# A change to a kernel

A Trainium2 kernel in raw Bass. Each change is traced through the code before it is run; then its result is given, and at the end why.

## The inputs

From the reference program:

~~~python
kernel_name = 'mk_adj_resnorm_d1_adj_r2_e8f7cf'
~~~

The reference program's inputs, by name, type and shape:

~~~text
x: float32 [32, 256, 384]
adj: float32 [32, 256, 256]
L0_gnn_wq: float32 [384, 384]
L0_gnn_bq: float32 [384]
L0_gnn_wk: float32 [384, 384]
L0_gnn_bk: float32 [384]
L0_gnn_wv: float32 [384, 384]
L0_gnn_bv: float32 [384]
L0_gnn_wo: float32 [384, 384]
L0_gnn_bo: float32 [384]
L0_gnn_w1: float32 [384, 1536]
L0_gnn_b1: float32 [1536]
L0_gnn_w2: float32 [1536, 384]
L0_gnn_b2: float32 [384]
L0_gnn_alpha1: float32 [384]
L0_gnn_gamma1: float32 [384]
L0_gnn_alpha2: float32 [384]
L0_gnn_gamma2: float32 [384]
~~~

## The kernel

This version passes the check below. Parts that the changes do not touch are left out, as marked.

~~~python
from contextlib import ExitStack
import concourse.bass as bass
from concourse import mybir
F32 = mybir.dt.float32
F32R = mybir.dt.float32r
ALU = mybir.AluOpType
ACT = mybir.ActivationFunctionType
P = 128
RMS_EPS = 1e-6
LN_EPS = 1e-5
def resnorm_kernel(nc, x, x_t, adj, wq, bq, wk, bk, wv, bv, wo, bo, w1, b1, w2, b2,
                   alpha1, gamma1, alpha2, gamma2, out):
    B, N, D = x.shape
    F = w1.shape[1]
    H = 8
    DH = D // H
    NPAIR = H // 2
    PW = 64 + DH
    KT = D // P
    FT = F // P
    BPB = 2
    TB = BPB * N
    NT = TB // P
    QT = N // P
    NBLK = B // BPB
    STEPS = H * BPB
    T_LAG, C_LAG = 3, 4
    LAST = STEPS + C_LAG
    TAIL = 14
    SLOTS = T_LAG + 1
    SCALE = float(DH) ** -0.5
    QK0, VP, QKP = 2, NT, 2 * (NPAIR - 1)
    PROJ = QK0 + VP + QKP
    PARTS = (3, 3, 1, 2, 1, 2, 1, 2, 1, 2, 1, 1, 1, 1, 1, 1)
# ... lines 35 to 39 left out
    with ExitStack() as ctx:
        cursor = [nc.sbuf_base + (-nc.sbuf_base) % 64]
        def put(name, shape, dt=F32, at=None):
            size = 4
            for n in shape[1:]:
                size *= n
            if at is None:
                at = cursor[0]
                cursor[0] += size + (-size) % 32
            return nc.alloc_sbuf_tensor_at(name, shape, dt, offset=at)
        def sem(name):
            return ctx.enter_context(nc.semaphore(name))
        wq_h, wq_l, wk_h, wk_l = [put(n, [P, KT, NPAIR * PW], F32R) for n in ("wq_h", "wq_l", "wk_h", "wk_l")]
        wv_h, wv_l = put("wv_h", [P, KT, D], F32R), put("wv_l", [P, KT, D], F32R)
        wo_h, wo_l = put("wo_h", [P, NPAIR, D], F32R), put("wo_l", [P, NPAIR, D], F32R)
# ... lines 55 to 61 left out
        mhalf = put("mhalf", [P, 1])
        nmax, rsum, rrec = [put(n, [P, STEPS * QT]) for n in ("nmax", "rsum", "rrec")]
        ss1, ms1, r1 = [put(n, [P, NT]) for n in ("ss1", "ms1", "r1")]
# ... lines 65 to 68 left out
        xt_h, xt_l, xt_raw = [], [], []
# ... lines 70 to 91 left out
        EARLY = 3
        LATE = 2 * D
        stage = [put(f"stage{n}", [P, KT * D], at=over_ctx + n * KT * D * 4) for n in range(EARLY)]
# ... lines 95 to 97 left out
        psum = ctx.enter_context(nc.psum_tensor("psum", [P, 8, 512], F32))
        PROJ_BANK, SCORE_BANK, PT_BANK, CTX_BANK = (0, 1), (2, 3), (4, 5), (6, 7)
        WO_BANK = (2, 3, 4, 5)
# ... lines 101 to 104 left out
        NCHUNK = EARLY + WO_CHUNKS + W1_CHUNKS + W2_CHUNKS
        w_in = [sem(f"w_in{n}") for n in range(NCHUNK)]
        const_in = sem("const_in")
        xt_in = [sem(f"xt_in{k}") for k in range(KT)]
        adj_in = sem("adj_in")
        x_in = [sem(f"x_in{t}") for t in range(NT)]
        xg_in = [sem(f"xg_in{t}") for t in range(2)]
        out_dma = [sem(f"out_dma{t}") for t in range(NT)]
        dve_past, pool_past = sem("dve_past"), sem("pool_past")
        zero_done = sem("zero_done")
        const_done = sem("const_done")
        ident_done = sem("ident_done")
        scaled = sem("scaled")
        wh_done = sem("wh_done")
        wl_done = sem("wl_done")
        proj_done = sem("proj_done")
        sc_done = sem("sc_done")
        pt_done = sem("pt_done")
        av_done = sem("av_done")
        wo_done = sem("wo_done")
# ... lines 125 to 139 left out
        max_done = sem("max_done")
        rec_done = sem("rec_done")
        pt_lo = sem("pt_lo")
# ... lines 143 to 153 left out
        xt_done = sem("xt_done")
        xt_hi = sem("xt_hi")
# ... lines 156 to 165 left out
        rstd_done = sem("rstd_done")
        def since(eng, semaphore, count):
            if not (isinstance(count, int) and count <= 0):
                eng.wait_ge(semaphore, count)
        def parts_at(s):
            if s >= STEPS:
                return []
            n = sum(PARTS[:s])
            return [(1 + m // (2 * KT), m // KT % 2, m % KT) for m in range(n, n + PARTS[s])]
        def projected_before(s):
            return [(p, which) for p, which, k in parts_at(s - 1) if k == KT - 1] if s > 0 else []
        chunks = [("wq", 0), ("wk", 0), ("wv", 0)] + [("wo", n) for n in range(WO_CHUNKS)] \
            + [("w1", n) for n in range(W1_CHUNKS)] + [("w2", n) for n in range(W2_CHUNKS)]
        WO_WHOLE = EARLY + WO_CHUNKS
        W1_WHOLE = [WO_WHOLE + (k + 1) * (F // LATE) for k in range(KT)]
        W2_WHOLE = [W1_WHOLE[-1] + n + 1 for n in range(W2_CHUNKS)]
        def stage_of(c):
            return stage[c if c < EARLY else EARLY + (c - EARLY) % 2]
        def chunk_at(s):
            c = EARLY + s - 1
            return c if s >= 1 and c < NCHUNK else None
        def chunk_parts(c):
            name, n = chunks[c]
            s = stage_of(c)
            if name in ("wq", "wk"):
                h, l = (wq_h, wq_l) if name == "wq" else (wk_h, wk_l)
                parts = []
                for kk in range(KT):
                    for a in range(2):
                        src = s[:, kk * D:(kk + 1) * D].rearrange("p (r a d) -> p r a d", r=NPAIR, a=2)[:, :, a, :]
                        dst = [w[:, kk, :].rearrange("p (r c) -> p r c", r=NPAIR)[:, :, 64 * a:64 * a + DH]
                               for w in (h, l)]
                        parts.append((src, *dst))
                return parts
            if name == "wv":
                return [(s[:, 0:KT * D].rearrange("p (k n) -> p k n", k=KT), wv_h[:, :, :], wv_l[:, :, :])]
            if name == "wo":
                v = s[:, :].rearrange("p (r n) -> p r n", r=2)
                return [(v[64 * a:64 * a + DH], *[w[64 * a:64 * a + DH, 2 * n:2 * n + 2, :] for w in (wo_h, wo_l)])
                        for a in range(2)]
            if name == "w1":
                k, m = divmod(n * LATE, F)
                return [(s[:, :], w1_h[:, k, m:m + LATE], w1_l[:, k, m:m + LATE])]
            v = s[:, :].rearrange("p (g n) -> p g n", g=2)
            return [(v, w2_h[:, 2 * n:2 * n + 2, :], w2_l[:, 2 * n:2 * n + 2, :])]
        pair_biases = [(bq, nbq), (bk, bkc), (bv, bvc)]
        NCONST = 2 * len(pair_biases) + 2 + 6
        block = ctx.enter_context(nc.Block())
        @block.sync
        def _(sp):
            def load_chunk(c):
                name, n = chunks[c]
                s = stage_of(c)
                if c >= EARLY + 2:
                    sp.wait_ge(wl_done, c - 1)
                if name in ("wq", "wk", "wv"):
                    w = {"wq": wq, "wk": wk, "wv": wv}[name]
                    sp.dma_start(s[:, 0:KT * D].rearrange("p (k n) -> p k n", k=KT),
                                 w.rearrange("(k p) n -> p k n", p=P)).then_inc(w_in[c], 16)
                elif name == "wo":
                    v = s[:, :].rearrange("p (r n) -> p r n", r=2)
                    src = wo.rearrange("(r a d) n -> a d r n", r=NPAIR, a=2)
                    for a in range(2):
                        sp.dma_start(v[64 * a:64 * a + DH], src[a, :, 2 * n:2 * n + 2, :]).then_inc(w_in[c], 16)
                elif name == "w1":
                    k, m = divmod(n * LATE, F)
                    sp.dma_start(s[:, :], w1[k * P:(k + 1) * P, m:m + LATE]).then_inc(w_in[c], 16)
                else:
                    sp.dma_start(s[:, :].rearrange("p (g n) -> p g n", g=2),
                                 w2[2 * n * P:2 * (n + 1) * P, :].rearrange("(g p) n -> p g n", p=P)
                                 ).then_inc(w_in[c], 16)
            def load_xt(i, odd, k):
                sp.dma_start(xt_raw[odd][:, k, :], x_t[k * P:(k + 1) * P, bass.ds(i * TB, TB)])\
                    .then_inc(xt_in[k], 16)
            def load_adj(i):
                sp.dma_start(nadj[:, :, :], adj_v[:, bass.ds(i * NT, NT), :]).then_inc(adj_in, 16)
            def load_x(dst, i, t, arrived):
                sp.dma_start(dst, xf[bass.ds(i * TB + t * P, P), :]).then_inc(arrived, 16)
            def loads_and_stores(i, odd, tail=True, more=True):
                if more:
                    since(sp, proj_done, i * PROJ)
                    for k in range(KT):
                        sp.wait_ge(xt_done, i * KT + k + 1)
                        load_xt(i + 1, 1 - odd, k)
                if tail:
                    j = i - 1
                    for t in range(2):
                        sp.wait_ge(w_done, j * NT + t + 1)
                        load_x(xg[:, t, :], j, t + 2, xg_in[t])
                    for t in range(NT):
                        sp.wait_ge(out_done, j * NT + t + 1)
                        sp.dma_start(outf[bass.ds(j * TB + t * P, P), :], x1[:, t, :]).then_inc(out_dma[t], 16)
                else:
                    for c in range(EARLY, NCHUNK):
                        load_chunk(c)
                    sp.wait_ge(wl_done, NCHUNK)
                for t in range(NT):
                    since(sp, out_dma[t], i * 16)
                    load_x(x1[:, t, :], i, t, x_in[t])
                if more:
                    sp.wait_ge(max_done, i * (STEPS * QT) + STEPS * QT)
                    load_adj(i + 1)
                for t in range(2):
                    since(sp, w_done, i * NT - NT + t + 3)
                    load_x(xg[:, t, :], i, t, xg_in[t])
            load_chunk(0)
            for k in range(KT):
                load_xt(0, 0, k)
            load_chunk(1)
            load_chunk(2)
            sp.wait_ge(zero_done, 1)
            for dram, tile in pair_biases:
                src = dram.rearrange("(r a d) -> a d r", r=NPAIR, a=2)
                for a in range(2):
                    sp.dma_start(tile[64 * a:64 * a + DH, :], src[a], allow_slow_non_contiguous=True).then_inc(const_in, 16)
            sp.dma_start(g1c[:, :], gamma1.rearrange("(k p) -> p k", p=P), allow_slow_non_contiguous=True).then_inc(const_in, 16)
            sp.dma_start(hb1[:, :], b1.rearrange("(f p) -> p f", p=P), allow_slow_non_contiguous=True).then_inc(const_in, 16)
            for tile, dram in ((bo_bc, bo), (gb2_bc, gamma1), (a1_bc, alpha1), (a2_bc, alpha2),
                               (g2_bc, gamma2), (junk, b2)):
                sp.dma_start(tile[:, :], dram.partition_broadcast(P)).then_inc(const_in, 16)
            load_adj(0)
            loads_and_stores(0, 0, tail=False)
# ... lines 288 to 292 left out
            for t in range(2):
                sp.wait_ge(w_done, j * NT + t + 1)
                load_x(xg[:, t, :], j, t + 2, xg_in[t])
            for t in range(NT):
                sp.wait_ge(out_done, j * NT + t + 1)
                sp.dma_start(outf[j * TB + t * P:j * TB + (t + 1) * P, :], x1[:, t, :]).then_inc(out_dma[t], 16)
            for t in range(NT):
                sp.wait_ge(out_dma[t], 16 * NBLK)
        @block.gpsimd
        def _(pool):
            def split_xt(i, odd, k):
                pool.wait_ge(xt_in[k], i * 16 + 16)
                pool.sem_inc(pool_past, 1)
                raw, high, low = xt_raw[odd][:, k, :], xt_h[odd][:, k, :], xt_l[odd][:, k, :]
                pool.tensor_scalar(high, raw, 1.0, 0.0, ALU.mult, ALU.add).then_inc(xt_hi, 1)
                pool.wait_ge(xt_hi, i * KT + k + 1)
                pool.tensor_tensor(low, raw, high.bitcast(F32), ALU.subtract).then_inc(xt_done, 1)
            def negate_adj(i):
                pool.wait_ge(adj_in, i * 16 + 16)
                pool.sem_inc(pool_past, 1)
                pool.tensor_scalar(nadj[:, :, :], nadj[:, :, :], -1.0, 0.0, ALU.mult, ALU.add).then_inc(nadj_done, 1)
            def normalise(i, s):
                pool.wait_ge(rec_done, i * STEPS + s + 1)
                pool.sem_inc(pool_past, 1)
                for q in range(QT):
                    c = s * QT + q
                    last = pool.tensor_scalar(prob[:, s % SLOTS, q * N:(q + 1) * N], prob[:, s % SLOTS, q * N:(q + 1) * N],
                                              rrec[:, c:c + 1], 0.0, ALU.mult, ALU.add)
                last.then_inc(prob_done, 1)
            def add_bo(i, t):
                pool.wait_ge(x_in[t], i * 16 + 16)
                pool.tensor_tensor(x1[:, t, :], x1[:, t, :], bo_bc[:, :], ALU.add).then_inc(x_done, 1)
            def add_xg(j, t):
                pool.wait_ge(xg_in[t % 2], j * 32 + 16 * (t // 2) + 16)
                pool.tensor_tensor(xg[:, t % 2, :], xg[:, t % 2, :], g2_bc[:, :], ALU.add).then_inc(xg_done, 1)
            def rsqrt_mean(sums, mean, root, t, eps, mean_done, root_done, count):
                pool.sem_inc(pool_past, 1)
                pool.tensor_scalar(mean[:, t:t + 1], sums[:, t:t + 1], 1.0 / D, eps, ALU.mult, ALU.add)\
                    .then_inc(mean_done, 1)
                pool.wait_ge(mean_done, count)
                pool.tensor_tensor(root[:, t:t + 1], mean[:, t:t + 1], mhalf[:, 0:1], ALU.pow).then_inc(root_done, 1)
            def norm1_root(i, t):
                pool.wait_ge(sq1_done, i * NT + t + 1)
                rsqrt_mean(ss1, ms1, r1, t, RMS_EPS, ms1_done, r1_done, i * NT + t + 1)
            def add_b2(i, t):
                pool.wait_ge(x1t_done, i * KT + KT)
                pool.tensor_tensor(x1[:, t, :], x1[:, t, :], gb2_bc[:, :], ALU.add).then_inc(x1b_done, 1)
            def norm2_root(j, t):
                pool.wait_ge(sq2_done, j * NT + t + 1)
                rsqrt_mean(ss2, ms2, r2, t, RMS_EPS, ms2_done, r2_done, j * NT + t + 1)
            def layer_mean(j, t):
                pool.wait_ge(w_done, j * NT + t + 1)
                pool.sem_inc(pool_past, 1)
                pool.tensor_scalar(nmean[:, t:t + 1], sw[:, t:t + 1], -1.0 / D, 0.0, ALU.mult, ALU.add)\
                    .then_inc(nmean_done, 1)
            def layer_root(j, t):
                pool.wait_ge(var_done, j * NT + t + 1)
                rsqrt_mean(sv, msv, rstd, t, LN_EPS, msv_done, rstd_done, j * NT + t + 1)
            def tail_step(j, s):
                if s == 0:
                    for t in range(NT):
                        norm2_root(j, t)
                for t in range(NT):
                    if s == (2, 3, 6, 7)[t]:
                        layer_mean(j, t)
                    if s == (5, 6, 9, 10)[t]:
                        layer_root(j, t)
                if s in (4, 5):
                    add_xg(j, s - 2)
            def work(i, odd, tail=True, more=True):
                for s in range(STEPS):
                    if tail:
                        tail_step(i - 1, s)
                    normalise(i, s)
                    if more and s in (6, 8, 9):
                        split_xt(i + 1, 1 - odd, (6, 8, 9).index(s))
                for t in range(NT):
                    add_bo(i, t)
                for t in range(NT):
                    norm1_root(i, t)
                for t in range(NT):
                    add_b2(i, t)
                if more:
                    negate_adj(i + 1)
                for t in range(2):
                    add_xg(i, t)
            pool.memset(ident[:, :], 0.0).then_inc(ident_done, 1)
            pool.memset(mhalf[:, :], -0.5)
            pool.wait_ge(ident_done, 1)
            pool.affine_select(out=ident[:, :], in_=ident[:, :], compare_op=ALU.not_equal, fill=1.0, base=0,
                               pattern=[[-1, P]], channel_multiplier=1).then_inc(ident_done, 1)
            pool.wait_ge(w_in[0], 16)
            pool.tensor_scalar(stage[0][:, 0:KT * D], stage[0][:, 0:KT * D], -SCALE, 0.0, ALU.mult, ALU.add)\
                .then_inc(scaled, 1)
            for k in range(KT):
                split_xt(0, 0, k)
            pool.wait_ge(const_in, 16 * NCONST)
            pool.tensor_scalar(nbq[:, :], nbq[:, :], -SCALE, 0.0, ALU.mult, ALU.add)
            pool.tensor_scalar(hb1[:, :], hb1[:, :], 0.5, 0.0, ALU.mult, ALU.add)
            pool.tensor_tensor(gb2_bc[:, :], gb2_bc[:, :], junk[:, :], ALU.add).then_inc(const_done, 1)
            negate_adj(0)
            work(0, 0, tail=False)
# ... lines 395 to 398 left out
            for s in range(TAIL):
                tail_step(NBLK - 1, s)
        @block.scalar
        def _(act):
            def weights_high(c):
                act.wait_ge(w_in[c], 32 if chunks[c][0] == "wo" else 16)
                if c == 0:
                    act.wait_ge(scaled, 1)
                for staged, high, _ in chunk_parts(c):
                    last = act.activation(high, staged, ACT.Copy)
                last.then_inc(wh_done, 1)
            def proj_high(n, bank, dst, bias=None):
                act.wait_ge(proj_done, n + 1)
                src = psum[0:dst.shape[0], bank, 0:dst.shape[1]]
                if bias is None:
                    act.activation(dst, src, ACT.Copy).then_inc(proj_h, 1)
                else:
                    act.activation(dst, src, ACT.Identity, bias=bias).then_inc(proj_h, 1)
            def qk_high(i, p, which):
                n = i * PROJ + (which if p == 0 else QK0 + VP + 2 * (p - 1) + which)
                since(act, sc_done, i * STEPS + 4 * (p - 1))
                proj_high(n, PROJ_BANK[which], (qh, kh)[which][p % 2][0:PW, :], (nbq, bkc)[which][0:PW, p:p + 1])
            def v_high(i, t):
                since(act, av_done, i * STEPS)
                proj_high(i * PROJ + QK0 + t, PROJ_BANK[t % 2], v_h[:, t, :])
            def exponentials(i, s):
                for q in range(QT):
                    c = s * QT + q
                    act.wait_ge(max_done, i * (STEPS * QT) + c + 1)
                    part = prob[:, s % SLOTS, q * N:(q + 1) * N]
                    act.activation(part, part, ACT.Exp, bias=nmax[:, c:c + 1], scale=-1.0,
                                   accum_out=rsum[:, c:c + 1]).then_inc(exp_done, 1)
            def pt_high(i, s):
                act.wait_ge(pt_done, i * STEPS + s + 1)
                since(act, av_done, i * STEPS + s - 1)
                act.activation(pt_h[:, s % 2, :], psum[:, PT_BANK[s % 2], :], ACT.Copy).then_inc(pt_hi, 1)
            def ctx_high(i, hd):
                p, a = hd // 2, hd % 2
                m = 64 if a == 0 else DH
                act.wait_ge(av_done, i * STEPS + 2 * hd + 2)
                act.activation(ctx_h[64 * a:64 * a + m, p, :], psum[0:m, CTX_BANK[hd % 2], :], ACT.Identity,
                               bias=bvc[64 * a:64 * a + m, p:p + 1]).then_inc(ctx_hi, 1)
            def square1(i, t):
                act.wait_ge(t1_done, i * NT + t + 1)
                act.activation(psum[:, WO_BANK[t], 0:D], x1[:, t, :], ACT.Square,
                               accum_out=ss1[:, t:t + 1]).then_inc(sq1_done, 1)
            def x1t_high(i, k):
                act.wait_ge(x1t_done, i * KT + k + 1)
                act.activation(x1t_h[:, k, :], psum[:, X1T_BANK[k], :], ACT.Identity,
                               bias=g1c[:, k:k + 1]).then_inc(x1t_hi, 1)
            def silu_terms(i, f):
                act.wait_ge(f1_done, i * FT + f + 1)
                if f >= 2:
                    act.wait_ge(g_lo, i * FT + f - 1)
                src = psum[:, F1_BANK[f % 2], :]
                act.activation(tnh[:, f % 2, :], src, ACT.Tanh, bias=hb1[:, f:f + 1], scale=0.5)
                act.activation(sil[:, f % 2, :], src, ACT.Identity, bias=hb1[:, f:f + 1], scale=0.5)\
                    .then_inc(tz_done, 1)
            def hidden_high(i, f):
                act.wait_ge(g_done, i * FT + f + 1)
                if f >= 4:
                    act.wait_ge(f2_step, i * 8 + f - 3)
                act.activation(g_h[:, f % 4, :], sil[:, f % 2, :], ACT.Copy).then_inc(g_hi, 1)
            def square2(j, t):
                act.wait_ge(z_done, j * NT + t + 1)
                act.activation(psum[:, F2_BANK[t], 0:D], x1[:, t, :], ACT.Square,
                               accum_out=ss2[:, t:t + 1]).then_inc(sq2_done, 1)
            def variance(j, t):
                act.wait_ge(nmean_done, j * NT + t + 1)
                since(act, var_done, j * NT + t)
                act.activation(junk[:, :], x1[:, t, :], ACT.Square, bias=nmean[:, t:t + 1],
                               accum_out=sv[:, t:t + 1]).then_inc(var_done, 1)
            def tail_step(j, s):
                if s == 0:
                    for t in range(NT):
                        square2(j, t)
                for t in range(NT):
                    if s == (6, 7, 10, 11)[t]:
                        variance(j, t)
            def work(i, odd, tail=True, more=True):
# ... lines 479 to 489 left out
                        pt_high(i, s - T_LAG)
                    if s < STEPS:
                        exponentials(i, s)
                    if not tail and chunk_at(s) is not None:
                        weights_high(chunk_at(s))
                if more:
                    for t in range(2):
                        v_high(i + 1, t)
                for t in range(NT):
                    square1(i, t)
                for k in range(KT):
                    x1t_high(i, k)
                if more:
                    for t in range(2, NT):
                        v_high(i + 1, t)
                for f in range(FT):
                    silu_terms(i, f)
                    hidden_high(i, f)
            act.wait_ge(zero_done, 1)
            for c in range(EARLY):
                weights_high(c)
            act.wait_ge(const_done, 1)
            for which in range(2):
                qk_high(0, 0, which)
            for t in range(NT):
                v_high(0, t)
            work(0, 0, tail=False)
            with act.Fori(1, NBLK - 2, 2) as i:
# ... lines 518 to 523 left out
        def _(dve):
            def low(dst, src, bias, high, done):
                if bias is None:
                    dve.tensor_tensor(dst, src, high.bitcast(F32), ALU.subtract).then_inc(done, 1)
                else:
                    dve.scalar_tensor_tensor(out=dst, in0=src, scalar=bias, in1=high.bitcast(F32),
                                             op0=ALU.add, op1=ALU.subtract).then_inc(done, 1)
            def weights_low(c):
                dve.wait_ge(wh_done, c + 1)
                for staged, high, lo in chunk_parts(c):
                    last = dve.tensor_tensor(lo, staged, high.bitcast(F32), ALU.subtract)
                last.then_inc(wl_done, 1)
            def qk_low(i, p, which):
                n = i * PROJ + (which if p == 0 else QK0 + VP + 2 * (p - 1) + which)
                dve.wait_ge(proj_h, n + 1)
                low((ql, kl)[which][p % 2][0:PW, :], psum[0:PW, PROJ_BANK[which], :],
                    (nbq, bkc)[which][0:PW, p:p + 1], (qh, kh)[which][p % 2][0:PW, :], proj_l)
            def v_low(i, t):
                dve.wait_ge(proj_h, i * PROJ + QK0 + t + 1)
                low(v_l[:, t, :], psum[:, PROJ_BANK[t % 2], 0:D], None, v_h[:, t, :], proj_l)
            def maxima(i, s):
# ... lines 545 to 550 left out
                for q in range(QT):
                    c = s * QT + q
                    dve.tensor_tensor_reduce(prob[:, s % SLOTS, q * N:(q + 1) * N],
                                             psum[:, SCORE_BANK[s % 2], q * N:(q + 1) * N],
                                             nadj[:, b * QT + q, :], 1.0, 3.0e38, ALU.add, ALU.min,
                                             nmax[:, c:c + 1]).then_inc(max_done, 1)
            def reciprocals(i, s):
                dve.wait_ge(exp_done, i * (STEPS * QT) + (s + 1) * QT)
                dve.reciprocal(rrec[:, s * QT:(s + 1) * QT], rsum[:, s * QT:(s + 1) * QT]).then_inc(rec_done, 1)
            def pt_low(i, s):
                dve.wait_ge(pt_hi, i * STEPS + s + 1)
                low(pt_l[:, s % 2, :], psum[:, PT_BANK[s % 2], :], None, pt_h[:, s % 2, :], pt_lo)
            def ctx_low(i, hd):
                p, a = hd // 2, hd % 2
                m = 64 if a == 0 else DH
                dve.wait_ge(ctx_hi, i * H + hd + 1)
                low(ctx_l[64 * a:64 * a + m, p, :], psum[0:m, CTX_BANK[hd % 2], :],
                    bvc[64 * a:64 * a + m, p:p + 1], ctx_h[64 * a:64 * a + m, p, :], ctx_lo)
            def residual1(i, t):
                dve.wait_ge(wo_done, i * NT + t + 1)
                dve.wait_ge(x_done, i * NT + t + 1)
                dve.tensor_tensor(x1[:, t, :], psum[:, WO_BANK[t], 0:D], x1[:, t, :], ALU.add).then_inc(t1_done, 1)
            def norm1(i, t):
                dve.wait_ge(r1_done, i * NT + t + 1)
                dve.scalar_tensor_tensor(out=x1[:, t, :], in0=x1[:, t, :], scalar=r1[:, t:t + 1], in1=a1_bc[:, :],
                                         op0=ALU.mult, op1=ALU.mult).then_inc(x1_done, 1)
            def x1t_low(i, k):
                dve.wait_ge(x1t_hi, i * KT + k + 1)
                low(x1t_l[:, k, :], psum[:, X1T_BANK[k], :], g1c[:, k:k + 1], x1t_h[:, k, :], x1t_lo)
            def hidden(i, f):
                dve.wait_ge(tz_done, i * FT + f + 1)
                dve.scalar_tensor_tensor(out=sil[:, f % 2, :], in0=tnh[:, f % 2, :], scalar=1.0, in1=sil[:, f % 2, :],
                                         op0=ALU.add, op1=ALU.mult).then_inc(g_done, 1)
                dve.wait_ge(g_hi, i * FT + f + 1)
                low(g_l[:, f % 4, :], sil[:, f % 2, :], None, g_h[:, f % 4, :], g_lo)
            def residual2(j, t):
                dve.wait_ge(f2_done, j * NT + t + 1)
                dve.wait_ge(x1b_done, j * NT + t + 1)
                dve.tensor_tensor(x1[:, t, :], psum[:, F2_BANK[t], 0:D], x1[:, t, :], ALU.add).then_inc(z_done, 1)
            def times_alpha2(j, t):
                dve.wait_ge(sq2_done, j * NT + t + 1)
                dve.tensor_tensor(x1[:, t, :], x1[:, t, :], a2_bc[:, :], ALU.mult).then_inc(za_done, 1)
            def residual3(j, t):
                dve.wait_ge(za_done, j * NT + t + 1)
                dve.wait_ge(r2_done, j * NT + t + 1)
                dve.wait_ge(xg_done, j * NT + t + 1)
                dve.scalar_tensor_tensor(out=x1[:, t, :], in0=x1[:, t, :], scalar=r2[:, t:t + 1],
                                         in1=xg[:, t % 2, :], op0=ALU.mult, op1=ALU.add,
                                         accum_out=sw[:, t:t + 1]).then_inc(w_done, 1)
            def layer_norm(j, t):
                dve.wait_ge(rstd_done, j * NT + t + 1)
                dve.tensor_scalar(x1[:, t, :], x1[:, t, :], nmean[:, t:t + 1], rstd[:, t:t + 1],
                                  ALU.add, ALU.mult).then_inc(out_done, 1)
            def tail_step(j, s):
                if s in (1, 2):
                    times_alpha2(j, 2 * s - 2)
                    times_alpha2(j, 2 * s - 1)
                for t in range(NT):
                    if s == (3, 4, 7, 8)[t]:
                        residual3(j, t)
                    if s == (8, 9, 12, 13)[t]:
                        layer_norm(j, t)
            def work(i, odd, tail=True, more=True):
# ... lines 614 to 632 left out
                        pt_low(i, s - T_LAG)
                    if tail and s > 0:
                        tail_step(i - 1, s)
                    if not tail and chunk_at(s) is not None:
                        weights_low(chunk_at(s))
                if more:
                    for t in range(2):
                        v_low(i + 1, t)
                for t in range(NT):
                    residual1(i, t)
                    if t > 0:
                        norm1(i, t - 1)
                norm1(i, NT - 1)
                for k in range(KT):
                    x1t_low(i, k)
                if more:
                    for t in range(2, NT):
                        v_low(i + 1, t)
                for f in range(FT):
                    hidden(i, f)
            for w in (nbq, bkc, bvc):
                last = dve.memset(w[:, :], 0.0)
            for w in (wq_h, wq_l, wk_h, wk_l):
                gaps = w[:, :, :].rearrange("p k (r c) -> p (k r) c", r=NPAIR)[:, :, DH:64]
                last = dve.memset(gaps.bitcast(F32), 0.0)
            for w in (wo_h, wo_l):
                last = dve.memset(w[32:64, :, :].bitcast(F32), 0.0)
            last.then_inc(zero_done, 1)
            for c in range(EARLY):
                weights_low(c)
            for which in range(2):
                qk_low(0, 0, which)
            for t in range(NT):
                v_low(0, t)
            work(0, 0, tail=False)
            with dve.Fori(1, NBLK - 2, 2) as i:
                work(i, 1)
# ... lines 670 to 675 left out
        @block.tensor
        def _(pe):
            def three(o, ah, al, bh, bl, start=True, stop=True):
                pe.matmul(o, ah, bh, start=start, stop=False)
                pe.matmul(o, ah, bl, start=False, stop=False)
                return pe.matmul(o, al, bh, start=False, stop=stop)
            def qk_part(i, odd, p, which, k):
                n = i * PROJ + (which if p == 0 else QK0 + VP + 2 * (p - 1) + which)
                if k == 0:
                    since(pe, proj_l, n - 1)
                if p == 0:
                    pe.wait_ge(xt_done, i * KT + k + 1)
                wh, wl = ((wq_h, wq_l), (wk_h, wk_l))[which]
                cols = slice(p * PW, (p + 1) * PW)
                last = three(psum[0:PW, PROJ_BANK[which], :], wh[:, k, cols], wl[:, k, cols],
                             xt_h[odd][:, k, :], xt_l[odd][:, k, :], start=(k == 0), stop=(k == KT - 1))
                if k == KT - 1:
                    last.then_inc(proj_done, 1)
            def v_tile(i, odd, t):
                n = i * PROJ + QK0 + t
                since(pe, proj_l, n - 1)
                tok = slice(t * P, (t + 1) * P)
                for k in range(KT):
                    last = three(psum[:, PROJ_BANK[t % 2], 0:D], xt_h[odd][:, k, tok], xt_l[odd][:, k, tok],
                                 wv_h[:, k, :], wv_l[:, k, :], start=(k == 0), stop=(k == KT - 1))
                last.then_inc(proj_done, 1)
            def scores(i, s):
                p, a, b = s // 4, s // 2 % 2, s % 2
                if s % 4 == 0:
                    pe.wait_ge(proj_l, i * PROJ + (2 if p == 0 else QK0 + VP + 2 * p))
                if s >= 2:
                    pe.wait_ge(max_done, i * (STEPS * QT) + (s - 1) * QT)
                else:
                    since(pe, tz_done, i * FT)
                rows = slice(64 * a, 64 * a + DH)
                for q in range(QT):
                    qs = slice(b * N + q * P, b * N + (q + 1) * P)
                    ks = slice(b * N, (b + 1) * N)
                    last = three(psum[:, SCORE_BANK[s % 2], q * N:(q + 1) * N],
                                 qh[p % 2][rows, qs], ql[p % 2][rows, qs], kh[p % 2][rows, ks], kl[p % 2][rows, ks])
                last.then_inc(sc_done, 1)
            def transposes(i, s):
                pe.wait_ge(prob_done, i * STEPS + s + 1)
                if s >= 2:
                    pe.wait_ge(pt_lo, i * STEPS + s - 1)
                else:
                    since(pe, sq2_done, i * NT - NT + s + 1)
                for kt in range(QT):
                    for q in range(QT):
                        last = pe.transpose(psum[:, PT_BANK[s % 2], kt * N + q * P:kt * N + (q + 1) * P],
                                            prob[:, s % SLOTS, q * N + kt * P:q * N + (kt + 1) * P], ident[:, :])
                last.then_inc(pt_done, 1)
            def context(i, s):
                hd, b = s // 2, s % 2
                m = 64 if hd % 2 == 0 else DH
                if s == 0:
                    pe.wait_ge(proj_l, i * PROJ + QK0 + VP)
                if b == 0:
                    if hd >= 2:
                        pe.wait_ge(ctx_lo, i * H + hd - 1)
                    else:
                        since(pe, sq2_done, i * NT - NT + 3 + hd)
                pe.wait_ge(pt_lo, i * STEPS + s + 1)
                cols = slice(hd * DH, hd * DH + m)
                for kt in range(QT):
                    ps = slice(kt * N, (kt + 1) * N)
                    last = three(psum[0:m, CTX_BANK[hd % 2], b * N:(b + 1) * N],
                                 v_h[:, b * QT + kt, cols], v_l[:, b * QT + kt, cols],
                                 pt_h[:, s % 2, ps], pt_l[:, s % 2, ps], start=(kt == 0), stop=(kt == QT - 1))
                last.then_inc(av_done, 1)
            def out_proj(i, t):
                if t < 2:
                    pe.wait_ge(max_done, i * (STEPS * QT) + (STEPS - 1 + t) * QT)
                else:
                    pe.wait_ge(pt_lo, i * STEPS + STEPS - 3 + t)
                tok = slice(t * P, (t + 1) * P)
                for p in range(NPAIR):
                    if t == 0:
                        pe.wait_ge(ctx_lo, i * H + 2 * (p + 1))
                        pe.wait_ge(wl_done, WO_WHOLE)
                    last = three(psum[:, WO_BANK[t], 0:D], ctx_h[0:PW, p, tok], ctx_l[0:PW, p, tok],
                                 wo_h[0:PW, p, :], wo_l[0:PW, p, :], start=(p == 0), stop=(p == NPAIR - 1))
                last.then_inc(wo_done, 1)
            def x1_transposes(i, t):
                pe.wait_ge(x1_done, i * NT + t + 1)
                if t == 0:
                    pe.wait_ge(sq1_done, i * NT + 1)
                for k in range(KT):
                    last = pe.transpose(psum[:, X1T_BANK[k], t * P:(t + 1) * P],
                                        x1[:, t, k * P:(k + 1) * P], ident[:, :])
                    if t == NT - 1:
                        last.then_inc(x1t_done, 1)
            def ff1(i, f):
                if f == 0:
# ... lines 770 to 773 left out
                for k in range(KT):
                    if f == 0:
                        pe.wait_ge(x1t_lo, i * KT + k + 1)
                        pe.wait_ge(wl_done, W1_WHOLE[k])
                    last = three(psum[:, F1_BANK[f % 2], :], w1_h[:, k, fs], w1_l[:, k, fs],
                                 x1t_h[:, k, :], x1t_l[:, k, :], start=(k == 0), stop=(k == KT - 1))
                last.then_inc(f1_done, 1)
            def ff2(i, f):
                pe.wait_ge(g_lo, i * FT + f + 1)
                if f % 2 == 0:
                    pe.wait_ge(wl_done, W2_WHOLE[f // 2])
                for t in range(NT):
                    tok = slice(t * P, (t + 1) * P)
                    last = three(psum[:, F2_BANK[t], 0:D], g_h[:, f % 4, tok], g_l[:, f % 4, tok],
                                 w2_h[:, f, :], w2_l[:, f, :], start=(f == 0), stop=(f == FT - 1))
                    if f == FT - 1:
                        last.then_inc(f2_done, 1)
                if f < 8:
                    last.then_inc(f2_step, 1)
            def work(i, odd, more=True):
                for s in range(STEPS + C_LAG):
# ... lines 795 to 797 left out
                        transposes(i, s - T_LAG)
                    for p, which, k in parts_at(s):
                        if p < NPAIR:
                            qk_part(i, odd, p, which, k)
                        elif more:
                            qk_part(i + 1, 1 - odd, 0, which, k)
                    if more and s in (STEPS + 1, STEPS + 2):
                        v_tile(i + 1, 1 - odd, s - STEPS - 1)
                    if s >= C_LAG:
                        context(i, s - C_LAG)
                for t in range(NT):
                    out_proj(i, t)
                x1_transposes(i, 0)
                if more:
                    v_tile(i + 1, 1 - odd, 2)
                for t in range(1, NT):
                    x1_transposes(i, t)
                if more:
                    v_tile(i + 1, 1 - odd, 3)
                for f in range(FT + 2):
                    if f < FT:
                        ff1(i, f)
                    if f >= 2:
                        ff2(i, f - 2)
            pe.wait_ge(ident_done, 2)
            pe.wait_ge(wl_done, 2)
            for which in range(2):
                for k in range(KT):
                    qk_part(0, 0, 0, which, k)
            pe.wait_ge(wl_done, 3)
            for t in range(NT):
                v_tile(0, 0, t)
            work(0, 0)
            with pe.Fori(1, NBLK - 2, 2) as i:
                work(i, 1)
                work(i + 1, 0)
            work(NBLK - 1, 1, more=False)
_INS = ["x", "x_t", "adj"] + ["L0_gnn_" + n for n in (
    "wq", "bq", "wk", "bk", "wv", "bv", "wo", "bo", "w1", "b1", "w2", "b2", "alpha1", "gamma1", "alpha2", "gamma2")]
def kernel(**inputs):
# ... lines 838 to 846 left out
    for name in _INS:
        a = _np.ascontiguousarray(data[name])
        arrays[f"in_{name}_dram"] = a
        args.append(nc.dram_tensor(f"in_{name}_dram", a.shape, _mybir.dt.from_np(a.dtype), kind="ExternalInput").ap())
    out = nc.dram_tensor("out_0_dram", x.shape, _mybir.dt.from_np(x.dtype), kind="ExternalOutput").ap()
# ... lines 852 to 855 left out
~~~

## The check

Each version is built for the chip and then run in the instruction-level simulator with its race detector on. The run must end, and the outputs must be finite and agree with the reference within bounds. A version can fail by a data race, a semaphore race, a deadlock, NaN or inf, wrong values, a read of memory that it has not written, or a refusal by the build. The simulator fills memory that was never written with NaN and refuses most reads of bytes that still belong to an earlier tile.

## Change 1, to the kernel above

~~~diff
--- before.py
+++ after.py
@@ -114,7 +114,7 @@
         zero_done = sem("zero_done")
         const_done = sem("const_done")
         ident_done = sem("ident_done")
-        scaled = sem("scaled")
+        xt1_hi, xt1_lo = sem("xt1_hi"), sem("xt1_lo")
         wh_done = sem("wh_done")
         wl_done = sem("wl_done")
         proj_done = sem("proj_done")
@@ -190,19 +190,17 @@
             if name in ("wq", "wk"):
                 h, l = (wq_h, wq_l) if name == "wq" else (wk_h, wk_l)
                 parts = []
-                for kk in range(KT):
-                    for a in range(2):
-                        src = s[:, kk * D:(kk + 1) * D].rearrange("p (r a d) -> p r a d", r=NPAIR, a=2)[:, :, a, :]
-                        dst = [w[:, kk, :].rearrange("p (r c) -> p r c", r=NPAIR)[:, :, 64 * a:64 * a + DH]
-                               for w in (h, l)]
-                        parts.append((src, *dst))
+                for a in range(2):
+                    src = s[:, 0:KT * D].rearrange("p (r a d) -> p r a d", a=2, d=DH)[:, :, a, :]
+                    dst = [w[:, :, :].rearrange("p k (r c) -> p (k r) c", r=NPAIR)[:, :, 64 * a:64 * a + DH]
+                           for w in (h, l)]
+                    parts.append((src, *dst))
                 return parts
             if name == "wv":
                 return [(s[:, 0:KT * D].rearrange("p (k n) -> p k n", k=KT), wv_h[:, :, :], wv_l[:, :, :])]
             if name == "wo":
                 v = s[:, :].rearrange("p (r n) -> p r n", r=2)
-                return [(v[64 * a:64 * a + DH], *[w[64 * a:64 * a + DH, 2 * n:2 * n + 2, :] for w in (wo_h, wo_l)])
-                        for a in range(2)]
+                return [(v[0:PW], wo_h[0:PW, 2 * n:2 * n + 2, :], wo_l[0:PW, 2 * n:2 * n + 2, :])]
             if name == "w1":
                 k, m = divmod(n * LATE, F)
                 return [(s[:, :], w1_h[:, k, m:m + LATE], w1_l[:, k, m:m + LATE])]
@@ -268,9 +266,10 @@
                 for t in range(2):
                     since(sp, w_done, i * NT - NT + t + 3)
                     load_x(xg[:, t, :], i, t, xg_in[t])
-            load_chunk(0)
             for k in range(KT):
                 load_xt(0, 0, k)
+                if k == 0:
+                    load_chunk(0)
             load_chunk(1)
             load_chunk(2)
             sp.wait_ge(zero_done, 1)
@@ -364,8 +363,8 @@
                     if tail:
                         tail_step(i - 1, s)
                     normalise(i, s)
-                    if more and s in (6, 8, 9):
-                        split_xt(i + 1, 1 - odd, (6, 8, 9).index(s))
+                    if more and s in (5, 7, 8):
+                        split_xt(i + 1, 1 - odd, (5, 7, 8).index(s))
                 for t in range(NT):
                     add_bo(i, t)
                 for t in range(NT):
@@ -376,16 +375,16 @@
                     negate_adj(i + 1)
                 for t in range(2):
                     add_xg(i, t)
+            pool.memset(mhalf[:, :], -0.5)
             pool.memset(ident[:, :], 0.0).then_inc(ident_done, 1)
-            pool.memset(mhalf[:, :], -0.5)
             pool.wait_ge(ident_done, 1)
             pool.affine_select(out=ident[:, :], in_=ident[:, :], compare_op=ALU.not_equal, fill=1.0, base=0,
                                pattern=[[-1, P]], channel_multiplier=1).then_inc(ident_done, 1)
-            pool.wait_ge(w_in[0], 16)
-            pool.tensor_scalar(stage[0][:, 0:KT * D], stage[0][:, 0:KT * D], -SCALE, 0.0, ALU.mult, ALU.add)\
-                .then_inc(scaled, 1)
-            for k in range(KT):
-                split_xt(0, 0, k)
+            split_xt(0, 0, 0)
+            pool.wait_ge(xt1_lo, 1)
+            pool.sem_inc(xt_hi, 1)
+            pool.sem_inc(xt_done, 1)
+            split_xt(0, 0, 2)
             pool.wait_ge(const_in, 16 * NCONST)
             pool.tensor_scalar(nbq[:, :], nbq[:, :], -SCALE, 0.0, ALU.mult, ALU.add)
             pool.tensor_scalar(hb1[:, :], hb1[:, :], 0.5, 0.0, ALU.mult, ALU.add)
@@ -402,10 +401,8 @@
         def _(act):
             def weights_high(c):
                 act.wait_ge(w_in[c], 32 if chunks[c][0] == "wo" else 16)
-                if c == 0:
-                    act.wait_ge(scaled, 1)
                 for staged, high, _ in chunk_parts(c):
-                    last = act.activation(high, staged, ACT.Copy)
+                    last = act.activation(high, staged, ACT.Copy, scale=-SCALE if c == 0 else 1.0)
                 last.then_inc(wh_done, 1)
             def proj_high(n, bank, dst, bias=None):
                 act.wait_ge(proj_done, n + 1)
@@ -493,10 +490,11 @@
                     if not tail and chunk_at(s) is not None:
                         weights_high(chunk_at(s))
                 if more:
-                    for t in range(2):
-                        v_high(i + 1, t)
+                    v_high(i + 1, 0)
                 for t in range(NT):
                     square1(i, t)
+                if more:
+                    v_high(i + 1, 1)
                 for k in range(KT):
                     x1t_high(i, k)
                 if more:
@@ -505,9 +503,14 @@
                 for f in range(FT):
                     silu_terms(i, f)
                     hidden_high(i, f)
+            act.wait_ge(ident_done, 1)
+            act.activation(r1[:, 0:1], mhalf[:, 0:1], ACT.Exp)
             act.wait_ge(zero_done, 1)
             for c in range(EARLY):
                 weights_high(c)
+                if c == 0:
+                    act.wait_ge(xt_in[1], 16)
+                    act.activation(xt_h[0][:, 1, :], xt_raw[0][:, 1, :], ACT.Copy).then_inc(xt1_hi, 1)
             act.wait_ge(const_done, 1)
             for which in range(2):
                 qk_high(0, 0, which)
@@ -531,7 +534,11 @@
             def weights_low(c):
                 dve.wait_ge(wh_done, c + 1)
                 for staged, high, lo in chunk_parts(c):
-                    last = dve.tensor_tensor(lo, staged, high.bitcast(F32), ALU.subtract)
+                    if c == 0:
+                        last = dve.scalar_tensor_tensor(out=lo, in0=staged, scalar=-SCALE, in1=high.bitcast(F32),
+                                                        op0=ALU.mult, op1=ALU.subtract)
+                    else:
+                        last = dve.tensor_tensor(lo, staged, high.bitcast(F32), ALU.subtract)
                 last.then_inc(wl_done, 1)
             def qk_low(i, p, which):
                 n = i * PROJ + (which if p == 0 else QK0 + VP + 2 * (p - 1) + which)
@@ -636,12 +643,13 @@
                     if not tail and chunk_at(s) is not None:
                         weights_low(chunk_at(s))
                 if more:
-                    for t in range(2):
-                        v_low(i + 1, t)
+                    v_low(i + 1, 0)
                 for t in range(NT):
                     residual1(i, t)
                     if t > 0:
                         norm1(i, t - 1)
+                if more:
+                    v_low(i + 1, 1)
                 norm1(i, NT - 1)
                 for k in range(KT):
                     x1t_low(i, k)
@@ -655,11 +663,14 @@
             for w in (wq_h, wq_l, wk_h, wk_l):
                 gaps = w[:, :, :].rearrange("p k (r c) -> p (k r) c", r=NPAIR)[:, :, DH:64]
                 last = dve.memset(gaps.bitcast(F32), 0.0)
-            for w in (wo_h, wo_l):
-                last = dve.memset(w[32:64, :, :].bitcast(F32), 0.0)
+            for s in stage[EARLY:]:
+                last = dve.memset(s[32:64, :], 0.0)
             last.then_inc(zero_done, 1)
             for c in range(EARLY):
                 weights_low(c)
+                if c == 0:
+                    dve.wait_ge(xt1_hi, 1)
+                    low(xt_l[0][:, 1, :], xt_raw[0][:, 1, :], None, xt_h[0][:, 1, :], xt1_lo)
             for which in range(2):
                 qk_low(0, 0, which)
             for t in range(NT):
@@ -743,19 +754,21 @@
                                  v_h[:, b * QT + kt, cols], v_l[:, b * QT + kt, cols],
                                  pt_h[:, s % 2, ps], pt_l[:, s % 2, ps], start=(kt == 0), stop=(kt == QT - 1))
                 last.then_inc(av_done, 1)
-            def out_proj(i, t):
-                if t < 2:
-                    pe.wait_ge(max_done, i * (STEPS * QT) + (STEPS - 1 + t) * QT)
-                else:
-                    pe.wait_ge(pt_lo, i * STEPS + STEPS - 3 + t)
+            def out_proj(i, t, pairs):
+                if pairs[0] == 0:
+                    if t < 2:
+                        pe.wait_ge(max_done, i * (STEPS * QT) + (STEPS - 1 + t) * QT)
+                    else:
+                        pe.wait_ge(pt_lo, i * STEPS + STEPS - 3 + t)
                 tok = slice(t * P, (t + 1) * P)
-                for p in range(NPAIR):
+                for p in pairs:
                     if t == 0:
                         pe.wait_ge(ctx_lo, i * H + 2 * (p + 1))
                         pe.wait_ge(wl_done, WO_WHOLE)
                     last = three(psum[:, WO_BANK[t], 0:D], ctx_h[0:PW, p, tok], ctx_l[0:PW, p, tok],
                                  wo_h[0:PW, p, :], wo_l[0:PW, p, :], start=(p == 0), stop=(p == NPAIR - 1))
-                last.then_inc(wo_done, 1)
+                if pairs[-1] == NPAIR - 1:
+                    last.then_inc(wo_done, 1)
             def x1_transposes(i, t):
                 pe.wait_ge(x1_done, i * NT + t + 1)
                 if t == 0:
@@ -801,12 +814,19 @@
                             qk_part(i, odd, p, which, k)
                         elif more:
                             qk_part(i + 1, 1 - odd, 0, which, k)
-                    if more and s in (STEPS + 1, STEPS + 2):
-                        v_tile(i + 1, 1 - odd, s - STEPS - 1)
+                    if more and s == STEPS + 1:
+                        v_tile(i + 1, 1 - odd, 0)
+                    if s == LAST - 1:
+                        out_proj(i, 0, range(NPAIR - 1))
                     if s >= C_LAG:
                         context(i, s - C_LAG)
-                for t in range(NT):
-                    out_proj(i, t)
+                out_proj(i, 1, range(NPAIR - 1))
+                for t in range(2):
+                    out_proj(i, t, range(NPAIR - 1, NPAIR))
+                for t in range(2, NT):
+                    out_proj(i, t, range(NPAIR))
+                if more:
+                    v_tile(i + 1, 1 - odd, 1)
                 x1_transposes(i, 0)
                 if more:
                     v_tile(i + 1, 1 - odd, 2)
@@ -820,8 +840,8 @@
                     if f >= 2:
                         ff2(i, f - 2)
             pe.wait_ge(ident_done, 2)
-            pe.wait_ge(wl_done, 2)
             for which in range(2):
+                pe.wait_ge(wl_done, which + 1)
                 for k in range(KT):
                     qk_part(0, 0, 0, which, k)
             pe.wait_ge(wl_done, 3)
~~~

### Trace

1. Hunks in order.
 - Semaphores: `scaled` goes; `xt1_hi`, `xt1_lo` come.
 - `chunk_parts`: wq/wk become two parts over all k; wo becomes one part over partitions 0:PW.
 - sync: `load_xt(0,0,0)` goes before `load_chunk(0)`.
 - gpsimd: `split_xt` moves from s=6,8,9 to 5,7,8; the `mhalf` memset goes first; the scaling of stage 0 goes; the k=1 split is replaced by a wait and two `sem_inc`.
 - scalar: Copy takes `scale=-SCALE` for c=0; v_high(1) moves after square1; an Exp writes `r1[:, 0:1]`; the k=1 high part is made here.
 - vector: fused low part for c=0; v_low(1) moves; stages 3 and 4 are zeroed instead of `wo_h`/`wo_l`; the k=1 low part is made here.
 - tensor: `out_proj` splits by pairs; v_tile 1 moves after it; the first weight waits become 1 and 2.

2. Shapes. Three split steps give KT=3, so D=384, DH=48, PW=112, NPAIR=4. The wq source is 1152 = 12·2·48 elements, viewed [P,12,48] for each a. The destination `"p k (r c) -> p (k r) c"` is [P,12,112], sliced 64a:64a+48. Flat k·4+r on both sides matches the old pairs. The gap memset uses the same view.

3. Scaling. Is wq still multiplied exactly once? The high part is Copy of `scale * in`, with -SCALE. The low part is `(staged * -SCALE) - high`, written by `scalar_tensor_tensor` with an immediate, as `hidden` does with 1.0. Both read raw stage 0. The only users of `scaled` were the removed Pool increment and Scalar wait. `nbq` keeps its own scaling. High plus low gives the scaled weight.

4. wo rows 48..63. These must be zero because ctx rows 48..63 hold another head's columns. Who writes them now? Vector zeroes `s[32:64, :]` of stages 3 and 4 before `zero_done`; sync waits `zero_done` before its constant loads and later loads chunks 3 and 4 into rows 0:48 and 64:112. With two wo chunks (r=2 of four pairs), each is the first use of its stage, so rows 48..63 remain zero. Scalar has waited `zero_done`, and Copy over 0:112 writes zeros; the low part is 0-0. Chunk 5 reuses stage 3 only after `wl_done` 4. Rows 112..127 are not read. The placement of stages 3 and 4 is left out, but chunk 3 is already loaded there with no wait of its own, so an earlier tenant is not indicated.

5. Exp warm-up. Does it read written bytes? `mhalf` is memset before `ident`, whose completion raises `ident_done`; each Pool core does its share in order and completion joins all cores, so 1 covers `mhalf`. `r1[:,0:1]` is next written by Pool after `sq1_done`, raised by Scalar later in its queue. No column is left in conflict.

6. The k=1 split. Scalar waits `xt_in[1]` 16, writes `xt_h[0][:,1]`, raises `xt1_hi`; Vector waits it, writes `xt_l`, raises `xt1_lo`; Pool waits that and raises `xt_hi` and `xt_done`. Counts: `xt_hi` 1, 2, then 3 at k=2, where the wait is 3; `xt_done` 1, 2, 3. Tensor's wait for 2 reaches both writers through Pool's wait. The next DMA on `xt_in[1]` follows `xt_done` 2, hence Scalar's wait.

7. Can the bare `sem_inc(xt_done)` come before the k=0 low part completes? Pool waited `xt_hi` 1, not the low part's completion. The Trainium skill's PSUM page states that sequencer-only semaphore operations do not wait for engine completion, so in principle Tensor's wait for 1 could be met by this increment. The increment must however follow `xt1_lo`, which follows w_in[0], two wide Copies of chunk 0, vector low parts and a k=1 split, while k=0's data was requested before chunk 0. So the values hold on any ordinary timing. Whether the detector orders a Pool `sem_inc` behind the preceding Pool instruction is not shown; this remains the open risk.

8. Start-up cycle. Vector zeroes, waits wh 1, then `xt1_hi`; Scalar needs w_in[0] and xt_in[1], both issued by sync before its first wait. Pool needs `xt_in[0]`, `xt_in[2]` and `xt1_lo` before the constants. Tensor waits wl 1 for wq and 2 for wk. No cycle.

9. Earlier splits at 5,7,8. Does writing `xt_h[1-odd]` overtake block i-1's readers? Sync loads raw only after `proj_done` i·PROJ, which counts all 2+NT+6 groups of block i-1; Pool waits that load. First Tensor use is at s=10 (PARTS cumulative 18 by s=9). Closed.

10. `out_proj`. At s=19, t=0 pairs 0..2 write bank 2 after `max_done` 30, i.e. scores 14, the last in that bank. `ctx_lo` up to 6 needs context 11; Tensor has issued through 14. Context 15 then uses bank 7 while bank 2's group is open: separate zero regions. t=1 uses bank 3 after `max_done` 32. Pair 3 waits `ctx_lo` 8, which context 15, already issued, feeds. `start` remains p=0 only and `stop` p=3; `wo_done` is raised in order 0,1,2,3. t=2,3 wait `pt_lo` 15 and 16. The unseen work lines of Scalar and Vector place ctx parts, but heads 0..5 depend on nothing later than context 11.

11. Moved v tile 1. Tensor: v0, out_proj, v1 (waits proj_l base+2), x1 transpose 0, v2 (base+3), transposes 1..3, v3 (base+4). Scalar: v0, four square1, v1. Vector: v0, four residual1 with norm1 0..2, v1, norm1 3. v_high(1) needs v1, issued with no dependence on norms; transpose 3 needs norm1 3, behind v_low(1), which needs v_high(1), which needs square1 0..3. All sources lie earlier; no cycle. Proj bank order n stays monotone.

12. Weighing. Memory, counts and bank orders close in the printed lines. The riskiest new access is Tensor's read of xt k=0 and k=1 behind `xt_done`, closed for k=1 by `pool.wait_ge(xt1_lo, 1)` and left to Pool's order for k=0. A semaphore race there is the main alternative; a pass is the forecast.

Verdict before the run: it passes the check (chance of passing: 66 in 100).

### Result

The version failed with a semaphore race.

~~~text
SemaphoreRace: Pool (I-487) increments semaphore 175:xt_done from 1 to 2 and is not ordered after PE (I-4423)'s wait for it >= 1, which can be met by Pool (I-484) (incremented it to 1) and also by this update: on hardware the wait may pass after either.
~~~

## Trying a fix

Step 7 found it: I-487 is the bare `pool.sem_inc(xt_done, 1)`, I-484 the k=0 subtraction, I-4423 Tensor's wait for 1. Neither `xt_hi` nor `xt1_lo` orders I-487 after I-484's increment; a Pool wait for `xt_done` 1 does, and keeps the split across engines.

~~~diff
--- before.py
+++ after.py
@@ -384,4 +384,5 @@
             pool.wait_ge(xt1_lo, 1)
             pool.sem_inc(xt_hi, 1)
+            pool.wait_ge(xt_done, 1)
             pool.sem_inc(xt_done, 1)
             split_xt(0, 0, 2)
~~~

The second increment now follows the first one, which every wait for 1 counts, so Tensor's and sync's waits for 1 are both safe. The bare `xt_hi` increment already follows Pool's wait for `xt_hi` 1. Counts stay 1, 2, 3, and the new wait needs only the k=0 split, already issued, so no cycle arises. The remaining risk is a second fault in the moved `out_proj`, the value tiles or the unprinted stage placement. Chance of passing: 83 in 100.

The patched version passed the check.

The pass confirms that the added wait closes the reported race. It cures the fault: the bare increment now follows the k=0 completion that waits for 1 count, so they stay safe. The patched version was not run on a chip. The split across engines stays; Pool gives up only the freedom to forward the count and start on k=2 before k=0's low half completes. No other printed place needs the same mend.

## Why change 1 failed

The deciding rule: an increment that a wait for at least a count does not count is safe if ordered after the wait or after the counted increments. The Trainium skill's PSUM page adds that sequencer-only operations wait for dispatch, not completion. Before the change, Pool's in-order compute instructions carried every increment of `xt_done`. By that page a chip could be harmed: the bare increment can overtake the low half.

The trace in hindsight. Step 7 asked the right question and cited the right rule, then set it aside with "the values hold on any ordinary timing". That rested on k=0's data being requested before chunk 0. A request order is not a landing order: the skill's DMA page says completion is not FIFO per issuing engine. Nor does anything in the chain through `w_in[0]`, Scalar, `xt_in[1]` and Vector wait for k=0's low half. The check judges order, not usual delays, so the step should have ended as a finding. Step 12 named this access as the riskiest and a semaphore race as the main alternative; it should have forecast the failure.

Step 6's "`xt_done` 1, 2, 3" assumed which increment comes first. Its wait for 2 does cover both slices; the wait for 1 is the one that fails. The printed `split_xt` never waits for its own low half, which could be read before any run.

To carry over. For each increment that a wait for at least a count does not count, check that it is ordered after that wait, or after the increments that the wait counts. A bare `sem_inc` that forwards the count of a slice moved to another engine needs this check, because it does not wait for the completion of the instruction before it. An argument from usual delays gives neither order.
